# A change to a kernel

A Trainium2 kernel in raw Bass. Each change is traced through the code before it is run; then its result is given, and at the end why.

## The inputs

From the reference program:

~~~python
kernel_name = 'mk_gnn_resnorm_d1_gnn_r8_9b1783'
~~~

The reference program's inputs, by name, type and shape:

~~~text
x: float32 [6250, 256]
src: int32 [106250]
dst: int32 [106250]
edge_weight1: float32 [106250, 1]
L0_gnn_Wq: float32 [256, 256]
L0_gnn_Wk: float32 [256, 256]
L0_gnn_Wv: float32 [256, 256]
L0_gnn_Wp: float32 [256, 256]
L0_gnn_bp: float32 [256]
L0_gnn_ln1_g: float32 [256]
L0_gnn_ln1_b: float32 [256]
L0_gnn_ln2_g: float32 [256]
L0_gnn_ln2_b: float32 [256]
L0_gnn_W1: float32 [256, 1024]
L0_gnn_b1: float32 [1024]
L0_gnn_W2: float32 [1024, 256]
L0_gnn_b2: float32 [256]
~~~

## The kernel

This version passes the check below. Parts that the changes do not touch are left out, as marked.

~~~python
import numpy as np
import concourse.bass as bass
from concourse import mybir
from concourse.alu_op_type import AluOpType as ALU
from contextlib import ExitStack
f32, i32, bf16 = mybir.dt.float32, mybir.dt.int32, mybir.dt.bfloat16
ACT = mybir.ActivationFunctionType
AX = mybir.AxisListType
P = 128
N, DIM, H, HD = 6250, 256, 8, 32
E = 106250
FFN = 4 * DIM
EPS = 1e-5
NT = 125
T_TILES = N // NT
E_TILES = -(-E // P)
STEPS = E_TILES + T_TILES - 1
BLK = 8
BLOCKS = STEPS // BLK
RING = 3
CT = 7
TAB = CT * P
HC = HD + 1
XC = H * HC
KVC = DIM + XC
# ... lines 26 to 34 left out
def tables_and_projections(nc, dram, sbuf):
    q_parts, t_acc = sbuf["q_parts"], sbuf["t_acc"]
    with ExitStack() as ctx:
        def sb(name, shape, dt):
            return ctx.enter_context(nc.sbuf_tensor("a_" + name, shape, dt))
        def pb(name, shape, dt):
            return ctx.enter_context(nc.psum_tensor("a_" + name, shape, dt))
        def sem(name):
            return ctx.enter_context(nc.semaphore(name))
# ... lines 44 to 52 left out
        ident = sb("ident", [P, P], f32)
# ... lines 54 to 61 left out
        turn = sb("turn", [P, T_TILES - 1], f32)
# ... lines 63 to 67 left out
        dst_i = sb("dst_i", [P, CT, P], i32)
        src_i = sb("src_i", [P, CT, P], i32)
        bias_g = sb("bias_g", [P, CT, P], f32)
        loc = sb("loc", [P, CT, P], f32)
        src_f = sb("src_f", [P, CT, P], f32)
# ... lines 73 to 80 stand in the diff
        fl_t = sb("fl_t", [P, 2, CT], f32)
        guard = sb("guard", [1, P], f32)
        idx_t = sb("idx_t", [P, CT, P], i32)
# ... lines 84 to 87 left out
        sp_go = sem("sp_go")
# ... lines 89 to 94 left out
        consts = sem("consts")
# ... lines 96 to 108 left out
        tabs_stored = sem("tabs_stored")
        block = ctx.enter_context(nc.Block())
        @block.gpsimd
        def _(pool):
            nc.gpsimd.iota(steps_i[:], pattern=[[P, CT]], base=0, channel_multiplier=1).then_inc(consts, 1)
            nc.gpsimd.iota(tid_i[:], pattern=[[1, T_TILES - 1]], base=1, channel_multiplier=0).then_inc(consts, 1)
            nc.gpsimd.memset(ones[:], 1.0).then_inc(consts, 1)
            nc.gpsimd.memset(guard[:], -7.0 * SENT).then_inc(consts, 1)
            nc.gpsimd.memset(ident[:], 0.0).then_inc(consts, 1)
            pool.wait_ge(consts, 5)
            nc.gpsimd.affine_select(out=ident[:], in_=ident[:], compare_op=ALU.not_equal, fill=1.0, base=0,
                                    pattern=[[-1, P]], channel_multiplier=1).then_inc(consts, 1)
            nc.gpsimd.memset(kvst[:], 1.0).then_inc(consts, 1)
            pool.wait_ge(edge_ready, 1)
            for c in range(CT):
                for dst, table in ((dst_i, "dst"), (src_i, "src"), (bias_g, "bias")):
                    nc.gpsimd.indirect_dma_start(
                        out=dst[:, c, :], out_offset=None, in_=dram[table],
                        in_offset=bass.IndirectOffsetOnAxis(ap=edge_i[:, c:c + 1], axis=0)).then_inc(rows_in, 16)
            nc.gpsimd.memset(t_acc[:], 0.0).then_inc(consts, 1)
            pool.wait_ge(loc_ready, 1)
            pool.dma_start(dram["loc"][1:TAB + 1, :].rearrange("(c p) e -> p c e", p=P), loc[:]).then_inc(loc_out, 16)
            pool.dma_start(dram["loc"][0:1, :], guard[:]).then_inc(loc_out, 16)
            pool.dma_start(dram["loc"][TAB + 1:TAB + 2, :], guard[:]).then_inc(loc_out, 16)
            pool.wait_ge(loc_out, 48)
            pool.dma_start(before[:], dram["loc"][0:TAB, P - 1:P].rearrange("(c p) o -> p (c o)", p=P),
                           allow_slow_non_contiguous=True).then_inc(near_in, 16)
            pool.dma_start(after[:], dram["loc"][2:TAB + 2, 0:1].rearrange("(c p) o -> p (c o)", p=P),
# ... lines 137 to 150 stand in the diff
                         allow_slow_non_contiguous=True).then_inc(last_in, 16)
            for h, name in enumerate(("Wk", "Wv")):
                sp.dma_start(wkv[:, :, h * DIM:(h + 1) * DIM],
# ... lines 154 to 156 left out
            def load_chunk(n, chunk):
                sp.dma_start(xc[:, n], xt[:, :, bass.ds(chunk * (CH * NT), XW)]).then_inc(x_in[n], 16)
            load_chunk(0, 0)
            load_chunk(1, 1)
            def store(tile, r, n):
                sp.wait_ge(kv_out, 2 * tile + 6)
                sp.sem_inc(sp_go, 1)
                sp.dma_start(dram["kv"][bass.ds(tile * NT, NT), :], kvst[0:NT, r, :]).then_inc(kv_stored[r], 16)
            with sp.Fori(0, CHUNKS // 2) as k:
                for n in range(2):
# ... lines 167 to 169 left out
                    sp.sem_inc(sp_go, 1)
                    load_chunk(n, 2 * k + n + 2)
            with sp.Fori(0, CHUNKS // 2 - 1) as k:
                for n in range(2):
                    sp.wait_ge(x_used, 2 * k + n + 1 + CHUNKS)
                    sp.sem_inc(sp_go, 1)
# ... lines 176 to 179 left out
        def _(pe):
# ... lines 181 to 185 left out
            with pe.Fori(0, CHUNKS // 2) as k:
                for n in range(2):
                    pe.wait_ge(x_in[n], 16 * k + 16)
                    for i in range(CH):
                        m = 5 * n + i
                        pe.wait_ge(kv_out, 20 * k + 2 * m + 2)
                        for c in range(2):
                            last = nc.tensor.matmul(kv_ps[m % 2][0:NT, :], xc[:, n, c, NT * i:NT * i + NT],
                                                    wkv[:, c, :], start=(c == 0), stop=(c == 1))
                        last.then_inc(kv_made, 1)
                    pe.drain().then_inc(x_used, 1)
            with pe.Fori(0, CHUNKS // 2) as k:
                for n in range(2):
                    pe.wait_ge(x_in[n], 16 * k + 16 + 16 * (CHUNKS // 2))
                    for i in range(CH):
                        m = 5 * n + i
                        pe.wait_ge(q_dve, 30 * k + 3 * m + 1)
                        for c in range(2):
                            last = nc.tensor.matmul(q_ps[m % 2][:, 0:DIM], xc[:, n, c, NT * i:NT * i + P],
                                                    wq[:, c, :], start=(c == 0), stop=(c == 1))
                        last.then_inc(q_made, 1)
                    pe.drain().then_inc(x_used, 1)
            pe.wait_ge(tabs_ready, 1)
            for c in range(CT):
                for n, src in enumerate((src_f, bias_g)):
                    if c > 0:
                        pe.wait_ge(tab_copied, 2 * c - 1 + n)
                    nc.tensor.transpose(tab_ps[n][:, 0:P], src[:, c, :], ident[:]).then_inc(tab_turned, 1)
        @block.scalar
        def _(act):
            act.sem_inc(kv_out, 4)
            act.wait_ge(consts, 7)
            with act.Fori(0, CHUNKS // 2) as k:
                for m in range(10):
# ... lines 220 to 225 left out
                    nc.scalar.activation(kvst[0:NT, r, 0:DIM], kv_ps[m % 2][0:NT, 0:DIM], ACT.Copy).then_inc(kv_out, 1)
                    nc.scalar.activation(
                        kvst[0:NT, r, DIM:KVC].rearrange("p (h c) -> p h c", c=HC)[:, :, 0:HD],
                        kv_ps[m % 2][0:NT, DIM:2 * DIM].rearrange("p (h c) -> p h c", c=HD), ACT.Copy).then_inc(kv_out, 1)
            with act.Fori(0, CHUNKS // 2) as k:
                for m in range(10):
                    act.wait_ge(q_made, 10 * k + m + 1)
                    nc.scalar.activation(q_parts[:, bass.ds(10 * k + m, 1), 0:DIM],
                                         q_ps[m % 2][:, 0:DIM], ACT.Copy).then_inc(q_hi, 1)
            for c in range(CT):
                for n, dst in enumerate((idx_t, bias_t)):
                    act.wait_ge(tab_turned, 2 * c + n + 1)
                    nc.scalar.activation(dst[:, c, :], tab_ps[n][:, 0:P], ACT.Copy).then_inc(tab_copied, 1)
# ... lines 239 to 243 left out
        def _(dve):
            done = [0]
            def step(ins):
                done[0] += 1
# ... lines 248 to 253 stand in the diff
            step(V.tensor_scalar(bound[:], tid_f[:], float(NT), None, ALU.mult))
            dve.wait_ge(last_in, 16)
            step(V.tensor_copy(last_f[:], last_i[:]))
            grid = [P, CT, T_TILES - 1]
            V.tensor_tensor(cmp[:], last_f[:].unsqueeze(2).to_broadcast(grid), bound[:].unsqueeze(1).to_broadcast(grid),
# ... lines 259 to 275 left out
            step(V.tensor_tensor(loc[:], loc[:], first_node[:].unsqueeze(2).to_broadcast(cube), ALU.subtract))
            dve.sem_inc(loc_ready, 1)
            step(V.memset(nq_s[:], 0.0))
            step(V.tensor_tensor(nq_s[:, :, 1:P], loc[:, :, 1:P], loc[:, :, 0:P - 1], ALU.not_equal))
            step(V.tensor_scalar(nq_s[:, :, 1:P], nq_s[:, :, 1:P], -BIG, None, ALU.mult))
# ... lines 281 to 287 stand in the diff
                step(V.tensor_scalar(fl_t[:, 0], loc[:, :, at], 0.0, None, ALU.is_ge))
                step(V.tensor_scalar(fl_t[:, 1], loc[:, :, at], NT - 1.0, None, ALU.is_le))
                step(V.tensor_tensor(flag[:, n], flag[:, n], fl_t[:, 0], ALU.mult))
                step(V.tensor_tensor(flag[:, n], flag[:, n], fl_t[:, 1], ALU.mult))
            step(V.tensor_tensor(flag[:, 2], loc[:, :, 0], loc[:, :, P - 1], ALU.is_equal))
            step(V.tensor_tensor(flag[:, 3], loc[:, :, 0], first_node[:], ALU.add))
            for at, n, to in ((P - 1, 1, ROW_LAST), (0, 0, ROW_FIRST)):
                step(V.tensor_tensor(wrk[0][:], loc[:], loc[:, :, at:at + 1].to_broadcast(cube), ALU.is_equal))
                step(V.tensor_tensor(wrk[0][:], wrk[0][:], flag[:, n].unsqueeze(2).to_broadcast(cube), ALU.mult))
# ... lines 297 to 303 stand in the diff
                for m in range(10):
                    n = m % 2
                    part = [q_parts[:, bass.ds(10 * k + m, 1), g * DIM:(g + 1) * DIM] for g in range(3)]
                    dve.wait_ge(q_hi, 10 * k + m + 1)
                    V.tensor_tensor(q_rest[:, n:n + 1, :], q_ps[n][:, 0:DIM].unsqueeze(1), part[0], ALU.subtract).then_inc(q_dve, 1)
# ... lines 309 to 311 left out
                    V.tensor_tensor(part[2], q_rest[:, n:n + 1, :], part[1], ALU.subtract).then_inc(q_dve, 1)
def edge_loop(nc, dram, sbuf):
    q_parts, t_acc = sbuf["q_parts"], sbuf["t_acc"]
    with ExitStack() as ctx:
        def sb(name, shape, dt):
            return ctx.enter_context(nc.sbuf_tensor("b_" + name, shape, dt))
        def pb(name, shape, dt):
            return ctx.enter_context(nc.psum_tensor("b_" + name, shape, dt))
        def sem(name):
            return ctx.enter_context(nc.semaphore(name))
# ... lines 322 to 328 stand in the diff
        lanes = sb("lanes", [P, BLK, XC], f32)
        flat = lanes[:].rearrange("p s c -> p (s c)")
        L = BLK * H
# ... lines 332 to 355 stand in the diff
        tiles_in = [sem(f"tiles_in{n}") for n in range(RING)]
        nq_in = [sem(f"nq_in{n}") for n in range(RING)]
        mod_in = sem("mod_in")
        gathered = [sem(f"gathered{n}") for n in range(RING)]
        kv_free = sem("kv_free")
        pool_go = sem("pool_go")
# ... lines 362 to 368 stand in the diff
        score_ready = sem("score_ready")
        score_turned = sem("score_turned")
        fwd_done = sem("fwd_done")
        max_ready = sem("max_ready")
# ... lines 373 to 381 stand in the diff
        cut_copied = sem("cut_copied")
        cut_stored = [sem(f"cut_stored{n}") for n in range(2)]
        max_stored = sem("max_stored")
        block = ctx.enter_context(nc.Block())
# ... lines 386 to 398 stand in the diff
                pool.wait_ge(kv_free, b + 1)
                pool.sem_inc(pool_go, 1)
                for j in range(BLK):
                    nc.gpsimd.indirect_dma_start(
                        out=kv[:, q * BLK + j, :], out_offset=None, in_=dram["kv"],
                        in_offset=bass.IndirectOffsetOnAxis(ap=idx[:, q, j:j + 1], axis=0)).then_inc(gathered[q], 16)
# ... lines 405 to 410 left out
        def _(sp):
            def load_idx(b, turn, q):
                sp.wait_ge(gathered[q], BLK * 16 * turn)
# ... lines 414 to 423 stand in the diff
                sp.wait_ge(score_ready, free)
                sp.sem_inc(sp_go, 1)
                sp.dma_start(bias[:, q, :], dram["bias_t"][:, bass.ds(b * BLK, BLK)]).then_inc(bias_in[q], 16)
                sp.wait_ge(max_ready, free)
# ... lines 428 to 441 stand in the diff
                sp.sem_inc(sp_go, 1)
# ... lines 443 to 457 stand in the diff
            with sp.Fori(0, TURNS) as k:
                for q in range(RING):
                    slot(RING * k + q, k, q)
            for b in range(RING * TURNS, BLOCKS):
                slot(b, TURNS, b % RING)
            sp.wait_ge(idx_in[RING - 1], 16 * (TURNS + 1))
            sp.wait_ge(max_stored, 32 * BLOCKS)
            for half in range(2):
# ... lines 466 to 472 stand in the diff
                return nc.values_load_multi_w_load_instructions(
                    tiles[0:1, q, :], engines=[PE], min_val=0, max_val=T_TILES - 1,
# ... lines 475 to 481 stand in the diff
                        last = nc.tensor.matmul(
                            q_ps[pair % 2][:, j % 2, :], pick_t[:, q, j * P:(j + 1) * P],
                            q_parts[:, bass.ds(tile[j], 1), part * DIM:(part + 1) * DIM],
                            start=(part == 0), stop=(part == 2))
                last.then_inc(q_ready, 1)
            def turn_score(b, q):
# ... lines 488 to 518 stand in the diff
                pick_q(0, 0, pair, tile)
# ... lines 520 to 535 stand in the diff
                    act.wait_ge(acc_done, BLK * b + j + 1)
# ... lines 537 to 559 stand in the diff
                V.tensor_tensor(prod[:, pair % 2], kv[:, q * BLK + 2 * pair:q * BLK + 2 * pair + 2, 0:DIM],
                                q_ps[pair % 2][:], ALU.mult).then_inc(prod_done, 1)
            def reduce(b, q, pair):
                dve.wait_ge(prod_done, 4 * b + pair + 1 + 2)
# ... lines 564 to 566 left out
            def finish_score(b, turn, q):
                dve.wait_ge(bias_in[q], 16 * turn + 16)
                dve.wait_ge(reduced, 4 * b + 4 + 2)
                s = score[:, q, :].rearrange("p (s h) -> p s h", h=H)
# ... lines 571 to 584 stand in the diff
                V.tensor_tensor_scan(seg_max[:, ::-1], nq[q][:, 1:NQ][:, ::-1], fwd[:, ::-1], -BIG,
                                     ALU.add, ALU.max).then_inc(max_ready, 1)
                if more:
                    dve.wait_ge(gathered[q1], BLK * 16 * t1 + BLK * 16)
# ... lines 589 to 592 left out
                V.tensor_tensor(diff[:], score[:, q, :], max_e, ALU.subtract).then_inc(diff_ready, 1)
                if more:
                    multiply(b + 1, q1, 2)
                    reduce(b + 1, q1, 1)
# ... lines 597 to 604 stand in the diff
                tile = nc.values_load_multi_w_load_instructions(
# ... lines 606 to 616 stand in the diff
                    dve.wait_ge(acc_done, BLK * b + j)
# ... lines 618 to 633 stand in the diff
                reduce(0, 0, pair)
# ... lines 635 to 643 stand in the diff
        def sb(name, shape, dt):
            return ctx.enter_context(nc.sbuf_tensor("m_" + name, shape, dt))
        def pb(name, shape, dt):
            return ctx.enter_context(nc.psum_tensor("m_" + name, shape, dt))
        def sem(name):
            return ctx.enter_context(nc.semaphore("m_" + name))
        rows = [P] * (CT - 1) + [STEPS - P * (CT - 1)]
        first = sb("first", [P, CT, XC], f32)
        last = sb("last", [P, CT, XC], f32)
# ... lines 653 to 670 left out
        ends = sb("ends", [P, CT], f32)
        at_i = sb("at_i", [P, CT], i32)
        sel = sb("sel", [H, XC], f32)
        ident = sb("ident", [P, P], f32)
# ... lines 675 to 677 left out
        consts = sem("consts")
# ... lines 679 to 700 left out
        def _(pool):
# ... lines 702 to 705 left out
            nc.gpsimd.memset(ident[:], 0.0).then_inc(consts, 1)
            nc.gpsimd.memset(sel[:], 1.0).then_inc(consts, 1)
            nc.gpsimd.iota(spare_i[:], pattern=[[P, CT]], base=N, channel_multiplier=1).then_inc(consts, 1)
            pool.wait_ge(consts, 10)
            nc.gpsimd.affine_select(out=ident[:], in_=ident[:], compare_op=ALU.not_equal, fill=1.0, base=0,
                                    pattern=[[-1, P]], channel_multiplier=1).then_inc(consts, 1)
            nc.gpsimd.affine_select(out=sel[:], in_=sel[:], compare_op=ALU.is_ge, fill=0.0, base=0,
                                    pattern=[[1, XC]], channel_multiplier=-HC).then_inc(consts, 1)
            pool.wait_ge(consts, 12)
            nc.gpsimd.affine_select(out=sel[:], in_=sel[:], compare_op=ALU.is_ge, fill=0.0, base=HC - 1,
                                    pattern=[[-1, XC]], channel_multiplier=HC).then_inc(consts, 1)
# ... lines 717 to 724 left out
        def _(sp):
            sp.wait_ge(consts, 5)
            full = P * (CT - 1)
            for n in range(2):
                sp.dma_start(maxes[:, n, 0:CT - 1, :], dram["cut_max"][n, 0:full * H]
                             .rearrange("(c p h) -> p c h", p=P, h=H)).then_inc(loaded, 16)
                sp.dma_start(maxes[0:rows[-1], n, CT - 1, :], dram["cut_max"][n, full * H:]
                             .rearrange("(p h) -> p h", h=H)).then_inc(loaded, 16)
            for n, f in enumerate((0, 2)):
                sp.dma_start(flag_row[:, n], dram["flag"][f:f + 1, :].to_broadcast([H, TAB])).then_inc(loaded, 16)
# ... lines 735 to 797 left out
        def _(dve):
            V = nc.vector
            done = [0]
            def step(ins):
                done[0] += 1
                ins.then_inc(made, 1)
                dve.wait_ge(made, done[0])
# ... lines 805 to 834 left out
            def scale(buf, n):
# ... lines 836 to 854 left out
def node_loop(nc, dram, out):
    with ExitStack() as ctx:
        def sb(name, shape, dt):
            return ctx.enter_context(nc.sbuf_tensor("n_" + name, shape, dt))
        def pb(name, shape, dt):
            return ctx.enter_context(nc.psum_tensor("n_" + name, shape, dt))
        def sem(name):
            return ctx.enter_context(nc.semaphore("n_" + name))
        R = 4
# ... lines 864 to 869 left out
        ident = sb("ident", [P, P], f32)
# ... lines 871 to 894 left out
        consts = sem("consts")
# ... lines 896 to 900 left out
        sp_go = sem("sp_go")
# ... lines 902 to 920 left out
        TURNS = (T_TILES - 3) // R
# ... lines 922 to 928 left out
        def _(sp):
# ... lines 930 to 941 left out
            def slot(t, r):
                if not isinstance(t, int) or t + 5 < T_TILES:
                    load(t + 5, (r + 1) % R)
                sp.wait_ge(res_ready, t + 1 + 2)
                sp.sem_inc(sp_go, 1)
                sp.dma_start(out[bass.ds(t * NT, NT), :], res[:, r % 2]).then_inc(res_stored[r % 2], 16)
# ... lines 948 to 959 left out
        def _(pool):
# ... lines 961 to 963 left out
            nc.gpsimd.affine_select(out=ident[:], in_=ident[:], compare_op=ALU.not_equal, fill=1.0, base=0,
                                    pattern=[[-1, P]], channel_multiplier=1).then_inc(consts, 1)
# ... lines 966 to 985 left out
            def slot(t, r, k, ahead):
                if ahead >= 2:
                    root(0, 3 * t + 3)
                    add_h1(t + 2, (r + 2) % R)
                root(1, 3 * t + 2 + min(ahead, 2))
                if ahead >= 3:
                    add_x(t + 3, (r + 3) % R, k + 1 if r >= 1 else k)
                root(2, 3 * t + 3 + min(ahead, 2))
            turns(pool, slot)
        @block.tensor
        def _(pe):
# ... lines 997 to 1036 left out
            def slot(t, r, k, ahead):
                n = r % 2
                turn_h1(t, n)
                if ahead >= 1:
                    project(t + 1, 1 - n)
                up(t, n)
                if ahead >= 2:
                    turn_attn(t + 2, n)
                down(t, n)
            turns(pe, slot)
        @block.scalar
        def _(act):
            act.wait_ge(w_in, 16 * 10)
            def copy_attn(t, n):
                act.wait_ge(attn_turned, t + 1)
                nc.scalar.activation(attn_t[:, n], at_ps, ACT.Copy).then_inc(attn_copied, 1)
            def copy_h1(t, n):
                act.wait_ge(h1_turned, t + 1)
                nc.scalar.activation(h1_t[:, n], ht_ps, ACT.Copy).then_inc(h1_copied, 1)
            def gelu(t, n):
                for half in range(2):
                    act.wait_ge(up_done, 2 * t + half + 1)
# ... lines 1059 to 1065 left out
            act.sem_inc(act_done, 2)
            copy_attn(0, 0)
            copy_attn(1, 1)
            def slot(t, r, k, ahead):
                n = r % 2
                copy_h1(t, n)
                gelu(t, n)
                if ahead >= 2:
                    copy_attn(t + 2, n)
            turns(act, slot)
        @block.vector
        def _(dve):
# ... lines 1078 to 1080 left out
            def divide(t, r, turn):
                n = r % 2
                dve.wait_ge(t_loaded[r], 16 * turn + 16)
# ... lines 1084 to 1091 left out
                V.tensor_tensor(attn[:, n].rearrange("p (h d) -> p h d", d=HD), v[:, :, 0:HD],
                                rden[:].unsqueeze(2).to_broadcast([NT, H, HD]), ALU.mult).then_inc(attn_ready, 1)
            def moments(buf, n, made_, base):
                dve.wait_ge(made_, base)
                V.bn_stats(stat[:, n], buf).then_inc(made_, 1)
                dve.wait_ge(made_, base + 1)
                dve.sem_inc(dve_go, 1)
                V.bn_aggr(mv[:, n], stat[:, n]).then_inc(made_, 1)
                dve.wait_ge(made_, base + 2)
# ... lines 1101 to 1103 left out
            def first_norm(t, r):
# ... lines 1105 to 1112 left out
                dve.wait_ge(rstd_ready, t + 1 if isinstance(t, int) and t < 2 else 3 * t - 3)
                V.scalar_tensor_tensor(h1[:, n], y[:], rstd[:, 0], vec["ln1_b"][0:NT], ALU.mult, ALU.add).then_inc(h1_ready, 1)
            def finish(t, r, count):
# ... lines 1116 to 1126 left out
                V.scalar_tensor_tensor(z[:], z[:], rstd[:, 1], x_b[:, r], ALU.mult, ALU.add).then_inc(made3, 1)
                moments(z[:], 2, made3, b + 5)
                dve.wait_ge(rstd_ready, count + 1)
                V.tensor_scalar(res[:, n], z[:], mv[:, 2, 0:1], rstd[:, 2], ALU.subtract, ALU.mult).then_inc(res_ready, 1)
            dve.sem_inc(res_ready, 2)
# ... lines 1132 to 1136 left out
            def slot(t, r, k, ahead):
                if ahead >= 2:
                    first_norm(t + 2, (r + 2) % R)
                if ahead >= 3:
                    divide(t + 3, (r + 3) % R, k + 1 if r >= 1 else k)
                dve.wait_ge(res_stored[r % 2], 16 * (2 * k + r // 2))
                finish(t, r, 3 * t + 2 + min(ahead, 2))
            turns(dve, slot)
def build(nc, dram, out):
    def scratch(name, shape, dt):
        dram[name] = nc.dram_tensor("d_" + name, shape, dt, kind="Internal").ap()
# ... lines 1148 to 1155 stand in the diff
    scratch("bias_t", [P, TAB], f32)
    scratch("cut", [2, STEPS, XC], f32)
    scratch("cut_max", [2, STEPS * H], f32)
    scratch("t", [N + TAB, XC], f32)
# ... lines 1160 to 1167 left out
def kernel(**inputs):
# ... lines 1169 to 1172 left out
    def rows(v, fill):
        v = v.reshape(-1)
        return np.concatenate([v, np.full(TAB * P - E, fill, v.dtype)]).reshape(TAB, P)
    x_t = a["x"].T
    arrays = {
# ... lines 1178 to 1183 stand in the diff
    dram = {n: nc.dram_tensor("in_" + n, v.shape, mybir.dt.from_np(v.dtype), kind="ExternalInput").ap()
            for n, v in arrays.items()}
    out = nc.dram_tensor("out", (N, DIM), f32, kind="ExternalOutput").ap()
# ... lines 1187 to 1189 left out
~~~

## The check

Each version is built for the chip and then run in the instruction-level simulator with its race detector on. The run must end, and the outputs must be finite and agree with the reference within bounds. A version can fail by a data race, a semaphore race, a deadlock, NaN or inf, wrong values, a read of memory that it has not written, or a refusal by the build. The simulator fills memory that was never written with NaN and refuses most reads of bytes that still belong to an earlier tile.

## Change 1, to the kernel above

~~~diff
--- before.py
+++ after.py
@@ -73,8 +73,7 @@
         wrk = [sb(f"wrk{n}", [P, CT, P], f32) for n in range(2)]
         row = sb("row", [P, CT, P], f32)
         nq_s = sb("nq_s", [P, CT, NQ], f32)
-        row_b = sb("row_b", [P, CT, P], bf16)
-        mod_b = sb("mod_b", [P, CT, P], bf16)
+        hot = sb("hot", [P, 2, 3, CT, P], bf16)
         before = sb("before", [P, CT], f32)
         after = sb("after", [P, CT], f32)
         flag = sb("flag", [P, 4, CT], f32)
@@ -137,14 +136,15 @@
                            allow_slow_non_contiguous=True).then_inc(near_in, 16)
             pool.wait_ge(tabs_ready, 1)
             pool.dma_start(dram["nq"].rearrange("(c p) e -> p c e", p=P), nq_s[:]).then_inc(tabs_stored, 16)
-            pool.dma_start(dram["row"].rearrange("(c p) e -> p c e", p=P), row_b[:]).then_inc(tabs_stored, 16)
-            pool.dma_start(dram["mod"].rearrange("(c p) e -> p c e", p=P), mod_b[:]).then_inc(tabs_stored, 16)
+            for n in range(2):
+                for g in range(3):
+                    pool.dma_start(dram["hot"][n, g].rearrange("(c p) e -> p c e", p=P), hot[:, n, g]).then_inc(tabs_stored, 16)
             pool.dma_start(dram["tile"].rearrange("o (c p) -> p (o c)", p=P), tile_i[:],
                            allow_slow_non_contiguous=True).then_inc(tabs_stored, 16)
             for n in range(4):
                 pool.dma_start(dram["flag"][n:n + 1, :].rearrange("o (c p) -> p (o c)", p=P), flag[:, n],
                                allow_slow_non_contiguous=True).then_inc(tabs_stored, 16)
-            pool.wait_ge(tabs_stored, 16 * 8)
+            pool.wait_ge(tabs_stored, 16 * 12)
         @block.sync
         def _(sp):
             sp.dma_start(last_i[:], dram["dst"][:, P - 1:P].rearrange("(c p) o -> p (c o)", p=P),
@@ -248,6 +248,11 @@
                 ins.then_inc(made, 1)
                 dve.wait_ge(made, done[0])
             V = nc.vector
+            def split(n):
+                step(V.tensor_tensor(wrk[0][:], row[:], row[:], ALU.mult))
+                step(V.tensor_copy(hot[:, n, 0], wrk[0][:]))
+                step(V.tensor_tensor(hot[:, n, 1], wrk[0][:], hot[:, n, 0], ALU.subtract))
+                step(V.tensor_copy(hot[:, n, 2], row[:]))
             dve.wait_ge(consts, 2)
             step(V.tensor_copy(steps_f[:], steps_i[:]))
             step(V.tensor_copy(tid_f[:], tid_i[:]))
@@ -281,7 +286,7 @@
             step(V.tensor_scalar(wrk[0][:], loc[:], NT - 1.0, 200.0, ALU.is_gt, ALU.mult))
             step(V.scalar_tensor_tensor(row[:], loc[:], -1.0, wrk[0][:], ALU.max, ALU.add))
             step(V.tensor_scalar(row[:], row[:], float(NO_ROW), None, ALU.min))
-            step(V.tensor_copy(row_b[:], row[:]))
+            split(0)
             dve.wait_ge(near_in, 32)
             for n, (at, near) in enumerate(((0, before), (P - 1, after))):
                 step(V.tensor_tensor(flag[:, n], loc[:, :, at], near[:], ALU.is_equal))
@@ -297,7 +302,7 @@
                 step(V.tensor_scalar(wrk[1][:], row[:], -1.0, float(to), ALU.mult, ALU.add))
                 step(V.tensor_tensor(wrk[1][:], wrk[1][:], wrk[0][:], ALU.mult))
                 step(V.tensor_tensor(row[:], row[:], wrk[1][:], ALU.add))
-            step(V.tensor_copy(mod_b[:], row[:]))
+            split(1)
             dve.sem_inc(tabs_ready, 1)
             dve.sem_inc(q_dve, 6)
             with dve.Fori(0, CHUNKS // 2) as k:
@@ -322,7 +327,6 @@
         PE, DVE = mybir.EngineType.PE, mybir.EngineType.DVE
         kv = sb("kv", [P, RING * BLK, KVC], f32)
         pick_t = sb("pick_t", [P, RING, BLK * P], bf16)
-        sum_t = sb("sum_t", [P, BLK * P], bf16)
         sum_w = sb("sum_w", [P, BLK * P], f32)
         xw = sb("xw", [P, 4, XC], f32)
         prod = sb("prod", [P, 2, 2, DIM], f32)
@@ -332,24 +336,29 @@
         nq = [flat[0:L, n * 132:n * 132 + NQ] for n in range(RING)]
         fwd = flat[0:L, 400:400 + P]
         seg_max = flat[0:L, 528:528 + P]
+        K0, KN = 64, 5
+        factors = flat.bitcast(bf16)
+        rowf = [factors[K0:K0 + KN, n * BLK * P:(n + 1) * BLK * P] for n in range(RING)]
+        modf = factors[K0:K0 + KN, RING * BLK * P:(RING + 1) * BLK * P]
+        grid_f = sb("grid_f", [P, P], f32)
+        grid = sb("grid", [P, P], bf16)
         idx = sb("idx", [P, RING, BLK], i32)
         bias = sb("bias", [P, RING, BLK], f32)
         tiles = sb("tiles", [1, RING, BLK], i32)
         score = sb("score", [P, RING, L], f32)
         diff = sb("diff", [P, L], f32)
         prob = sb("prob", [P, L], f32)
-        iota_p_i = sb("iota_p_i", [P, 1], i32)
-        iota_p = sb("iota_p", [P, 1], f32)
+        one = sb("one", [P, 1], f32)
         ident = sb("ident", [P, P], f32)
-        ident_b = sb("ident_b", [P, P], bf16)
         q_ps = [pb(f"q_ps{n}", [P, 2, DIM], f32) for n in range(2)]
         o_ps = [pb(f"o_ps{n}", [P, 512], f32) for n in range(4)]
-        sum_ps = pb("sum_ps", [P, BLK * P], bf16)
+        hot_ps = pb("hot_ps", [P, 512], f32)
         turn_ps = pb("turn_ps", [P, 512], f32)
         score_t = turn_ps[0:L, 0:P]
         max_e = turn_ps[:, P:P + L]
         consts = sem("consts2")
-        iota_ready = sem("iota_ready")
+        grid_in = sem("grid_in")
+        grid_ready = sem("grid_ready")
         idx_in = [sem(f"idx_in{n}") for n in range(RING)]
         row_in = [sem(f"row_in{n}") for n in range(RING)]
         bias_in = [sem(f"bias_in{n}") for n in range(RING)]
@@ -362,7 +371,8 @@
         pe_go = sem("pe_go")
         dve_go = sem("dve_go")
         sp_go = sem("sp_go")
-        pick_ready = sem("pick_ready")
+        hot_made = sem("hot_made")
+        hot_used = sem("hot_used")
         q_ready = sem("q_ready")
         prod_done = sem("prod_done")
         reduced = sem("reduced")
@@ -373,9 +383,6 @@
         max_turned = sem("max_turned")
         diff_ready = sem("diff_ready")
         prob_ready = sem("prob_ready")
-        sumt_ready = sem("sumt_ready")
-        sum_turned = sem("sum_turned")
-        sum_ready = sem("sum_ready")
         x_ready = sem("x_ready")
         summed = sem("summed")
         acc_done = sem("acc_done")
@@ -386,13 +393,13 @@
         TURNS = BLOCKS // RING
         @block.gpsimd
         def _(pool):
-            nc.gpsimd.iota(iota_p_i[:], pattern=[[0, 1]], base=0, channel_multiplier=1).then_inc(consts, 1)
+            nc.gpsimd.memset(factors[K0:K0 + KN, :], 1.0).then_inc(consts, 1)
+            pool.wait_ge(consts, 1)
+            nc.gpsimd.memset(one[:], 1.0).then_inc(consts, 1)
             nc.gpsimd.memset(ident[:], 0.0).then_inc(consts, 1)
-            nc.gpsimd.memset(ident_b[:], 0.0).then_inc(consts, 1)
             pool.wait_ge(consts, 3)
-            for m in (ident, ident_b):
-                nc.gpsimd.affine_select(out=m[:], in_=m[:], compare_op=ALU.not_equal, fill=1.0, base=0,
-                                        pattern=[[-1, P]], channel_multiplier=1).then_inc(consts, 1)
+            nc.gpsimd.affine_select(out=ident[:], in_=ident[:], compare_op=ALU.not_equal, fill=1.0, base=0,
+                                    pattern=[[-1, P]], channel_multiplier=1).then_inc(consts, 1)
             def gather(b, turn, q):
                 pool.wait_ge(idx_in[q], 16 * turn + 16)
                 pool.sem_inc(pool_go, 1)
@@ -414,10 +421,6 @@
                 sp.sem_inc(sp_go, 1)
                 sp.dma_start(idx[:, q, :], dram["idx"][:, bass.ds(b * BLK, BLK)]).then_inc(idx_in[q], 16)
             def load(b, q, free):
-                sp.wait_ge(q_ready, 4 * free)
-                sp.sem_inc(sp_go, 1)
-                sp.dma_start(pick_t[:, q, :], dram["row"][bass.ds(b * BLK, BLK), :].rearrange("s e -> (s e)")
-                             .unsqueeze(0).to_broadcast([P, BLK * P])).then_inc(row_in[q], 16)
                 sp.wait_ge(acc_done, BLK * free)
                 sp.sem_inc(sp_go, 1)
                 sp.dma_start(tiles[:, q, :], dram["tile"][:, bass.ds(b * BLK, BLK)]).then_inc(tiles_in[q], 16)
@@ -428,14 +431,23 @@
                 sp.sem_inc(sp_go, 1)
                 sp.dma_start(nq[q], dram["nq"][bass.ds(b * BLK, BLK), :].unsqueeze(1)
                              .to_broadcast([BLK, H, NQ])).then_inc(nq_in[q], 16)
+            def load_rows(b, q):
+                sp.dma_start(rowf[q][0:3, :].rearrange("g (s e) -> g s e", e=P),
+                             dram["hot"][0, :, bass.ds(b * BLK, BLK), :]).then_inc(row_in[q], 16)
             def load_mod(b):
-                sp.wait_ge(sum_turned, b)
-                sp.sem_inc(sp_go, 1)
-                sp.dma_start(sum_t[:], dram["mod"][bass.ds(b * BLK, BLK), :].rearrange("s e -> (s e)")
-                             .unsqueeze(0).to_broadcast([P, BLK * P])).then_inc(mod_in, 16)
+                sp.dma_start(modf[0:3, :].rearrange("g (s e) -> g s e", e=P),
+                             dram["hot"][1, :, bass.ds(b * BLK, BLK), :]).then_inc(mod_in, 16)
             def slot(b, turn, q):
                 if not isinstance(b, int) or b + 3 < BLOCKS:
                     load_idx(b + 3, turn + 1, q)
+                if not isinstance(b, int) or b + 3 < BLOCKS:
+                    sp.wait_ge(hot_made, 4 * b + 2)
+                    sp.sem_inc(sp_go, 1)
+                    load_rows(b + 3, q)
+                if not isinstance(b, int) or b + 1 < BLOCKS:
+                    sp.wait_ge(hot_made, 4 * b + 6)
+                    sp.sem_inc(sp_go, 1)
+                    load_mod(b + 1)
                 if not isinstance(b, int) or b + 2 < BLOCKS:
                     load(b + 2, (q + 2) % RING, b)
                 sp.wait_ge(max_ready, b + 1)
@@ -443,15 +455,16 @@
                 for n, at in enumerate((0, P - 1)):
                     sp.dma_start(dram["cut_max"][n:n + 1, bass.ds(b * L, L)].rearrange("o l -> l o"),
                                  seg_max[:, at:at + 1], allow_slow_non_contiguous=True).then_inc(max_stored, 16)
-                if not isinstance(b, int) or b + 1 < BLOCKS:
-                    load_mod(b + 1)
                 for half in range(2):
                     sp.wait_ge(cut_copied, BLK * b + 4 * half + 4 + 4)
                     sp.sem_inc(sp_go, 1)
                     sp.dma_start(dram["cut"][:, bass.ds(b * BLK + 4 * half, 4), :],
                                  lanes[ROW_FIRST:ROW_LAST + 1, 4 * half:4 * half + 4, :]).then_inc(cut_stored[half], 16)
+            sp.dma_start(grid_f[K0:K0 + KN, :], dram["grid"]).then_inc(grid_in, 16)
+            sp.wait_ge(consts, 4)
             for b in range(3):
                 load_idx(b, 0, b)
+                load_rows(b, b)
             load(0, 0, 0)
             load(1, 1, 0)
             load_mod(0)
@@ -466,7 +479,7 @@
                 sp.wait_ge(cut_stored[half], 16 * BLOCKS)
         @block.tensor
         def _(pe):
-            pe.wait_ge(consts, 5)
+            pe.wait_ge(consts, 4)
             def load_tiles(turn, q):
                 pe.wait_ge(tiles_in[q], 16 * turn + 16)
                 pe.sem_inc(pe_go, 1)
@@ -475,7 +488,7 @@
                     skip_runtime_bounds_check_because="a count of at most T_TILES - 1 comparisons")[1]
             def pick_q(b, q, pair, tile):
                 if pair == 0:
-                    pe.wait_ge(pick_ready, b + 1)
+                    pe.wait_ge(hot_used, 3 if isinstance(b, int) and b == 0 else 4 * b + 1)
                 pe.wait_ge(prod_done, 4 * b + pair + 1)
                 for j in (2 * pair, 2 * pair + 1):
                     for part in range(3):
@@ -488,31 +501,57 @@
                 pe.wait_ge(score_ready, b + 1)
                 pe.sem_inc(pe_go, 1)
                 nc.tensor.transpose(score_t, score[:, q, :], ident[:]).then_inc(score_turned, 1)
-            def slot(b, turn, q, more):
-                q1 = (q + 1) % RING
+            def hot_rows(b, turn, q, half, n):
+                if half == 0:
+                    pe.wait_ge(row_in[q], 16 * turn + 16)
+                pe.wait_ge(hot_used, n + 1)
+                nc.tensor.matmul(hot_ps[:], grid[K0:K0 + KN, :], rowf[q][:, half * 512:(half + 1) * 512],
+                                 start=True, stop=True).then_inc(hot_made, 1)
+            def hot_mod(b, half, n):
+                if half == 0:
+                    pe.wait_ge(mod_in, 16 * b + 16)
+                pe.wait_ge(hot_used, n + 1)
+                for j in range(4):
+                    at = (4 * half + j) * P
+                    last = nc.tensor.matmul(hot_ps[:, j * P:(j + 1) * P], modf[:, at:at + P], grid[K0:K0 + KN, :],
+                                            start=True, stop=True)
+                last.then_inc(hot_made, 1)
+            def slot(b, turn, q, more, more2):
+                q1, q2 = (q + 1) % RING, (q + 2) % RING
+                t2 = turn + 1 if q >= 1 else turn
+                n = 4 * b + 6
                 if more:
                     tile = load_tiles(turn + 1 if q == 2 else turn, q1)
-                    for pair in range(2):
-                        pick_q(b + 1, q1, pair, tile)
+                    pick_q(b + 1, q1, 0, tile)
+                    if more2:
+                        hot_rows(b + 2, t2, q2, 0, n)
+                    pick_q(b + 1, q1, 1, tile)
                 pe.wait_ge(max_ready, b + 1)
                 pe.sem_inc(pe_go, 1)
                 nc.tensor.transpose(max_e, seg_max, ident[0:L, 0:L]).then_inc(max_turned, 1)
-                pe.wait_ge(sumt_ready, b + 1)
-                pe.wait_ge(sum_ready, b)
-                for j in range(BLK):
-                    last = nc.tensor.transpose(sum_ps[:, j * P:(j + 1) * P], sum_t[:, j * P:(j + 1) * P], ident_b[:])
-                last.then_inc(sum_turned, 1)
                 if more:
+                    if more2:
+                        hot_rows(b + 2, t2, q2, 1, n + 1)
                     for pair in range(2, 4):
                         pick_q(b + 1, q1, pair, tile)
-                pe.wait_ge(sum_ready, b + 1)
                 for j in range(BLK):
-                    pe.wait_ge(x_ready, BLK * b + j + 1)
+                    if j % 4 == 0:
+                        pe.wait_ge(hot_used, 4 * b + (6 if more else 4) + j // 4)
+                    if j % 2 == 0:
+                        pe.wait_ge(x_ready, BLK // 2 * b + j // 2 + 1)
                     pe.wait_ge(cut_copied, BLK * b + j + 1)
                     nc.tensor.matmul(o_ps[j % 4][:, 0:XC], sum_w[:, j * P:(j + 1) * P], xw[:, j % 4, :],
                                      start=True, stop=True).then_inc(summed, 1)
                     if j == 3 and more:
                         turn_score(b + 1, q1)
+                    if j % 4 == 3 and more:
+                        hot_mod(b + 1, j // 4, n + (2 if more2 else 0) + j // 4)
+            pe.wait_ge(grid_ready, 1)
+            for b in range(2):
+                for half in range(2):
+                    hot_rows(b, 0, b, half, 2 * b + half)
+            for half in range(2):
+                hot_mod(0, half, 4 + half)
             pe.sem_inc(summed, 4)
             tile = load_tiles(0, 0)
             for pair in range(4):
@@ -520,16 +559,28 @@
             turn_score(0, 0)
             with pe.Fori(0, TURNS) as k:
                 for q in range(RING):
-                    slot(RING * k + q, k, q, True)
+                    slot(RING * k + q, k, q, True, True)
             for b in range(RING * TURNS, BLOCKS):
-                slot(b, TURNS, b % RING, b + 1 < BLOCKS)
+                slot(b, TURNS, b % RING, b + 1 < BLOCKS, b + 2 < BLOCKS)
         @block.scalar
         def _(act):
             act.sem_inc(cut_copied, 4)
-            def slot(b):
-                act.wait_ge(sum_turned, b + 1)
-                act.wait_ge(summed, BLK * b + 4)
-                nc.scalar.activation(sum_w[:], sum_ps[:], ACT.Copy).then_inc(sum_ready, 1)
+            act.sem_inc(hot_used, 1)
+            act.wait_ge(consts, 4)
+            act.wait_ge(grid_in, 16)
+            nc.scalar.activation(grid[K0:K0 + KN, :], grid_f[K0:K0 + KN, :], ACT.Copy).then_inc(grid_ready, 1)
+            def hot(dst, n):
+                act.wait_ge(hot_made, n + 1)
+                nc.scalar.activation(dst, hot_ps[:], ACT.Relu, scale=-1.0, bias=one[:]).then_inc(hot_used, 1)
+            def hot_rows(q, half, n):
+                hot(pick_t[:, q, half * 512:(half + 1) * 512], n)
+            def hot_mod(half, n):
+                hot(sum_w[:, half * 512:(half + 1) * 512], n)
+            def slot(b, q, more, more2):
+                n = 4 * b + 6
+                if more2:
+                    for half in range(2):
+                        hot_rows((q + 2) % RING, half, n + half)
                 act.wait_ge(diff_ready, b + 1)
                 nc.scalar.activation(prob[:], diff[:], ACT.Exp).then_inc(prob_ready, 1)
                 for j in range(BLK):
@@ -537,23 +588,26 @@
                     if j % 4 == 0:
                         act.wait_ge(cut_stored[j // 4], 16 * b)
                     nc.scalar.activation(lanes[96:P, j, :], o_ps[j % 4][96:P, 0:XC], ACT.Copy).then_inc(cut_copied, 1)
+                    if j == 1 and more:
+                        hot_mod(0, n + (2 if more2 else 0))
+                if more:
+                    hot_mod(1, n + (3 if more2 else 1))
+            for b in range(2):
+                for half in range(2):
+                    hot_rows(b, half, 2 * b + half)
+            for half in range(2):
+                hot_mod(half, 4 + half)
             with act.Fori(0, TURNS) as k:
                 for q in range(RING):
-                    slot(RING * k + q)
+                    slot(RING * k + q, q, True, True)
             for b in range(RING * TURNS, BLOCKS):
-                slot(b)
+                slot(b, b % RING, b + 1 < BLOCKS, b + 2 < BLOCKS)
         @block.vector
         def _(dve):
             V = nc.vector
-            dve.wait_ge(consts, 5)
-            V.tensor_copy(iota_p[:], iota_p_i[:]).then_inc(iota_ready, 1)
-            dve.wait_ge(iota_ready, 1)
             dve.sem_inc(prod_done, 2)
             dve.sem_inc(reduced, 2)
             dve.sem_inc(kv_free, RING)
-            def pick(b, turn, q):
-                dve.wait_ge(row_in[q], 16 * turn + 16)
-                V.tensor_scalar(pick_t[:, q, :], pick_t[:, q, :], iota_p[:], None, ALU.is_equal).then_inc(pick_ready, 1)
             def multiply(b, q, pair):
                 dve.wait_ge(reduced, 4 * b + pair + 1)
                 dve.wait_ge(q_ready, 4 * b + pair + 1)
@@ -571,14 +625,11 @@
                 V.scalar_tensor_tensor(s, s, float(1.0 / np.sqrt(HD)),
                                        bias[:, q, :].unsqueeze(2).to_broadcast([P, BLK, H]),
                                        ALU.mult, ALU.add).then_inc(score_ready, 1)
-            def slot(b, turn, q, more, more2):
+            def slot(b, turn, q, more):
                 q1, t1 = (q + 1) % RING, (turn + 1 if q == 2 else turn)
-                q2, t2 = (q + 2) % RING, (turn + 1 if q >= 1 else turn)
                 dve.wait_ge(nq_in[q], 16 * turn + 16)
                 dve.wait_ge(score_turned, b + 1)
                 V.tensor_tensor_scan(fwd, nq[q][:, 0:P], score_t, -BIG, ALU.add, ALU.max).then_inc(fwd_done, 1)
-                dve.wait_ge(mod_in, 16 * b + 16)
-                V.tensor_scalar(sum_t[:], sum_t[:], iota_p[:], None, ALU.is_equal).then_inc(sumt_ready, 1)
                 dve.wait_ge(fwd_done, b + 1)
                 dve.wait_ge(max_stored, 32 * b)
                 dve.wait_ge(max_turned, b)
@@ -597,8 +648,6 @@
                     multiply(b + 1, q1, 3)
                     reduce(b + 1, q1, 2)
                     reduce(b + 1, q1, 3)
-                    if more2:
-                        pick(b + 2, t2, q2)
                     finish_score(b + 1, t1, q1)
                 dve.wait_ge(tiles_in[q], 16 * turn + 16)
                 dve.sem_inc(dve_go, 1)
@@ -606,11 +655,12 @@
                     tiles[0:1, q, :], engines=[DVE], min_val=0, max_val=T_TILES - 1,
                     skip_runtime_bounds_check_because="a count of at most T_TILES - 1 comparisons")[1]
                 def weigh(j):
-                    dve.wait_ge(summed, BLK * b + j + 1)
+                    dve.wait_ge(summed, BLK * b + j + 2)
                     ins = V.tensor_tensor(
-                        xw[:, j % 4, :].rearrange("p (h c) -> p h c", c=HC),
-                        kv[:, q * BLK + j, DIM:KVC].rearrange("p (h c) -> p h c", c=HC),
-                        prob[:, j * H:(j + 1) * H].unsqueeze(2).to_broadcast([P, H, HC]), ALU.mult)
+                        xw[:, j % 4:j % 4 + 2, :].rearrange("p s (h c) -> p s h c", c=HC),
+                        kv[:, q * BLK + j:q * BLK + j + 2, DIM:KVC].rearrange("p s (h c) -> p s h c", c=HC),
+                        prob[:, j * H:(j + 2) * H].rearrange("p (s h) -> p s h", h=H).unsqueeze(3)
+                        .to_broadcast([P, 2, H, HC]), ALU.mult)
                     ins.then_inc(x_ready, 1)
                 def accumulate(j):
                     dve.wait_ge(summed, BLK * b + j + 1 + 4)
@@ -618,16 +668,15 @@
                     at = t_acc[:, bass.ds(tile[j], 1), :]
                     V.tensor_tensor(at, at, o_ps[j % 4][:, 0:XC].unsqueeze(1), ALU.add).then_inc(acc_done, 1)
                 dve.wait_ge(prob_ready, b + 1)
-                for j in range(BLK):
+                weigh(0)
+                for j in range(2, BLK, 2):
                     weigh(j)
-                    if j >= 2:
-                        accumulate(j - 2)
-                dve.wait_ge(x_ready, BLK * b + BLK)
+                    accumulate(j - 2)
+                    accumulate(j - 1)
+                dve.wait_ge(x_ready, BLK // 2 * b + BLK // 2)
                 dve.sem_inc(kv_free, 1)
                 accumulate(BLK - 2)
                 accumulate(BLK - 1)
-            pick(0, 0, 0)
-            pick(1, 0, 1)
             dve.wait_ge(gathered[0], BLK * 16)
             for pair in range(4):
                 multiply(0, 0, pair)
@@ -635,9 +684,9 @@
             finish_score(0, 0, 0)
             with dve.Fori(0, TURNS) as k:
                 for q in range(RING):
-                    slot(RING * k + q, k, q, True, True)
+                    slot(RING * k + q, k, q, True)
             for b in range(RING * TURNS, BLOCKS):
-                slot(b, TURNS, b % RING, b + 1 < BLOCKS, b + 2 < BLOCKS)
+                slot(b, TURNS, b % RING, b + 1 < BLOCKS)
 def merge_cuts(nc, dram, sbuf):
     t_acc = sbuf["t_acc"]
     with ExitStack() as ctx:
@@ -1148,8 +1197,7 @@
     scratch("kv", [N, KVC], f32)
     scratch("loc", [TAB + 2, P], f32)
     scratch("nq", [TAB, NQ], f32)
-    scratch("row", [TAB, P], bf16)
-    scratch("mod", [TAB, P], bf16)
+    scratch("hot", [2, 3, TAB, P], bf16)
     scratch("tile", [1, TAB], i32)
     scratch("flag", [4, TAB], f32)
     scratch("idx", [P, TAB], i32)
@@ -1178,6 +1226,8 @@
         "dst": rows(a["dst"], SENT), "src": rows(a["src"], 0), "bias": rows(a["edge_weight1"], 0), "x": a["x"],
         "xT": np.concatenate([x_t, x_t, np.zeros((DIM, XT_COLS - 2 * N), x_t.dtype)], axis=1),
     }
+    at = np.arange(P, dtype=np.float32)
+    arrays["grid"] = np.stack([at * 0 + 1, at * 0 + 1, -2 * at, at * at // P * P, at * at % P])
     for n in ("Wq", "Wk", "Wv", "Wp", "W1", "W2", "b1", "bp", "ln1_g", "ln1_b", "b2", "ln2_g", "ln2_b"):
         arrays[n] = a["L0_gnn_" + n]
     arrays = {n: np.ascontiguousarray(v) for n, v in arrays.items()}
~~~

### Trace

1. Hunks in order.
 - Phase A: `row_b`, `mod_b` become `hot` [P,2,3,CT,P] bf16. Seven table stores become twelve in all, and `tabs_stored` waits 192. `split` adds DVE steps.
 - Edge loop memory: `sum_t`, `iota_p`, `ident_b` and `sum_ps` go. `factors` (a bf16 view of `lanes`), `grid_f`, `grid`, `one` and `hot_ps` come.
 - Semaphores: `grid_in`, `grid_ready`, `hot_made`, `hot_used` replace the pick and sum ones.
 - Pool: `consts` now ends at 4.
 - SP: `load_rows(b+3)` and `load_mod(b+1)` move to the top of the slot.
 - PE: `hot_rows`, `hot_mod`. ACT: Relu makes the one-hots.
 - DVE: `pick` goes and `weigh` covers two steps.
 - DRAM: `hot` scratch and the `grid` input.

2. Arithmetic. The matmul forms r² − 2pr + p², and `scale=-1.0, bias=one[:]` gives relu(1 − (r−p)²). The old `row_b` held r in bf16. If |r| ≤ 256, r² splits into an 8-bit head and a small remainder, both exact. The grid rows 1, 1, −2p, p²//128·128 (at most 126·128) and p²%128 fit bf16. r = −1 gives (p+1)² ≥ 1, hence 0. Ones for factor rows 3 and 4 come from the Pool memset. The values hold.

3. Orientation. `hot_rows` has `grid` stationary, so output is [node, edge], as `pick_t` needs. `hot_mod` has `modf` stationary, so output is [edge, node], as `sum_w` needs. Both operands start at partition 64, a legal row tile. Each `hot_mod` matmul starts and stops its own 128 columns. A start clears bits but not data, per the Trainium skill's PSUM page, so the four blocks survive.

4. Space. PSUM: 2 + 4 + 1 + 1 = 8 banks. `factors` has 2·8·264 = 4224 columns and uses 4·1024 = 4096. Partitions 64 to 68 lie between `nq`/`fwd`/`seg_max` (0 to 63) and the cut copies (96 up). Phase A grows by 7168 bytes, and its total cannot be formed because lines 54 to 67 are left out.

5. Stores. 1 + 6 + 1 + 4 = 12, matching `16 * 12`. `consts`: factors, one, ident, select = 4. SP waits 4 before `load_rows`, so the memset cannot overwrite loaded rows. `wrk[0]` is free at both `split` calls: the next use recomputes it.

6. Hot numbering. The prologue uses n = 0 to 5. Slot b uses 4b+6 to 4b+9, so slot b+1 starts at 4b+10. ACT follows the same order.
 - Rows of block B end at n = 4B−1, used at 4B+1: `4 * b + 1`. B = 0 ends at n = 1, used at 3.
 - `sum_w` half 0 of block b is n = 4b+4, used at 4b+6, as waited. For b = 109 the previous slot lacks rows, so n = 4b+2, used at 4b+4, the other branch.
 - Each PE write waits `hot_used` n+1, and each ACT read waits `hot_made` n+1. The single bank alternates.

7. Overwrites. `pick_t` slot for b+2 held b−1, whose matmuls precede `hot_rows` on PE. MATMULs complete in program order (TensorE page), so `hot_made` covers them. `sum_w` half 0 is rewritten only after PE passes j = 3, half 1 after j = 7.

8. Does ACT block at j = 1 in `hot_mod(0)`? PE reaches j = 3 with `cut_copied` 8b+4 (previous block plus 4), `x_ready` 4b+2 and the next score. `weigh(2)` needs `summed` 8b+4, already reached. `load_mod(b+1)` needs `hot_made` 4b+6, the end of PE's slot b−1. PE's j = 4 needs copy j = 0, which ACT issued earlier. No cycle appears.

9. DVE pairs. xw slots 0,1 are last read by j = 4,5 of b−1: `summed` 8b+2. `weigh(4)` waits 8b+6, after j = 0,1. Even-j `x_ready` counts 4b + j/2 + 1. Each operand is written with three free dimensions. `accumulate(j-2)` and `(j-1)` wait for matmuls whose products have already been issued. This holds.

10. Rewriting rows and mod. `load_rows(b+3, q)` waits `hot_made` 4b+2: b = 0 needs 2; b = 2 needs 8 and waits 10. `load_mod(b+1)` waits 4b+6, which is mod b's second half. Dropping the `q_ready` wait in `load` leaves `acc_done` 8·free, which follows PE's tile read and picks of that block through `summed`.

11. Last trips. E_TILES = 831, STEPS = 880, BLOCKS = 110, TURNS = 36. The Fori runs b = 0 to 107 with b not an int, so the guard `b + 3 < BLOCKS` is bypassed. At b = 107 SP issues `load_idx(110)` and now also `load_rows(110, 2)`. Rows 880 to 887 are inside TAB = 896, so the source is in bounds and written.

12. Who waits for that DMA? It takes `row_in[2]` to 16·37 = 592. PE's last wait on `row_in[2]` is for block 107: 16·36 = 576. For b = 108 and 109 `more2` is False, so no `hot_rows` follows. The surplus index load is closed by `sp.wait_ge(idx_in[RING - 1], 16 * (TURNS + 1))`; nothing printed does the same for `row_in[2]`. The other SP closers wait `max_stored` and `cut_stored`. Neither is a wait on `row_in[2]`. The before version issued rows only to b+2 = 109, all consumed, so this is new.

13. Consequence. At the phase's end the ExitStack releases both `row_in[2]` and `lanes` while sixteen increments are formally outstanding. Does SBUF overlap a later tensor? `q_parts` and `t_acc` take about 129600 bytes and `lanes` starts 68480 above the phase's base, so perhaps near 198080. Later tensors may not reach there, and the totals are hidden. The semaphore is more exposed: later phases allocate their own, and a cleared or reused number meets increments no wait orders. Whether the Block's exit itself drains DMAs is not printed.

14. Weighing. Numbers, banks, counts and the new pipeline hold up to the last loop trip. The one fault is the unawaited `load_rows(110, 2)`. Its first effect would most likely be an unordered increment of `row_in[2]` against the semaphore's release or reuse, next a data race on its bytes. The forecast is a semaphore race, with a pass possible if the block's end covers outstanding DMAs.

Verdict before the run: it fails with a semaphore race (chance of passing: 42 in 100).

### Result

The version failed with a semaphore race.

~~~text
SemaphoreRace: The program ends on core 0 but no engine of the core is ordered after these semaphore increments. Wait for each on core 0 before the program ends (a plain Pool drain also waits for Pool's own DMAs):
  semaphore $138 row_in2: SP (I-1593) (incremented it to 592)
~~~

## Trying a fix

Steps 11 and 12 found this fault: `row_in2` at 592 is 16·37, the completion of `load_rows(110, 2)` that SP issues at b = 107 in the last Fori trip. PE's last wait there is 576. SP needs a closing wait beside the one on `idx_in[RING - 1]`.

~~~diff
--- before.py
+++ after.py
@@ -475,4 +475,5 @@
                 slot(b, TURNS, b % RING)
             sp.wait_ge(idx_in[RING - 1], 16 * (TURNS + 1))
+            sp.wait_ge(row_in[RING - 1], 16 * (TURNS + 1))
             sp.wait_ge(max_stored, 32 * BLOCKS)
             for half in range(2):
~~~

Slot 2 gets one prologue load and 36 loop loads, so 16·37 = 592 is reached and the new wait cannot hang. It orders the surplus write and its increments before the phase ends. `row_in[0]` and `row_in[1]` end at loads for blocks 108 and 109, both waited by PE, and `mod_in` ends at block 109. The message names only this semaphore; a value fault hidden behind it remains the small risk. Chance of passing: 88 in 100.

The patched version passed the check.

The run confirms that a closing wait for 592 removes the reported race; the patched version was not run on a chip. The patch cures the fault: SP is now ordered after the full count of the surplus row load, and the extra wait holds only SP's closing sequence. It takes back no part of the change. `load_rows(110, 2)` is still issued and its data never used.

## Why change 1 failed

The deciding rule comes from the message: some engine must be ordered after every DMA's semaphore increment before the program ends. Before the change, `pick` on DVE waited for each row load. The new wait asks for the full count, after which the Trainium skill's DMA page says the data has landed. Harm on a chip is unsettled: two blocks and later phases follow the load, so a late landing is unlikely, but whether its bytes are reused is not printed.

The trace in hindsight. The forecast of a semaphore race was right, and steps 11 and 12 decided it.

Step 1 is false: "Seven table stores become twelve in all". The stores were `nq`, `row`, `mod`, `tile` and four flags, eight, as `16 * 8` says.

Step 13 rests on left-out lines for the sizes of `q_parts` and `t_acc` and for later allocation. Its reuse of the semaphore is a guess; the message names only the program's end. The data race that step 14 ranks next is not reported. Since the patched version adds only the wait and passes, the check found no fault in the arithmetic, banks, counts and ordering of steps 2 to 10.

To carry over. When a prefetch inside a runtime loop is moved further ahead, compute the last trip's issue and its final semaphore value, and find what orders some engine after it before the program ends, such as a wait for that value; a guard on a Python int does not stop a loop register.
